# A change to a kernel

A Trainium2 kernel in Tile for eight cores. Each change is traced through the code before it is run; then its result is given, and at the end why.

## The kernel

This version passes the check below.

~~~python
import contextlib
import numpy as np
import ml_dtypes
from concourse import mybir, bass
F32 = mybir.dt.float32
BF = mybir.dt.bfloat16
I32 = mybir.dt.int32
AF = mybir.ActivationFunctionType
ALU = mybir.AluOpType
AX = mybir.AxisListType
W8 = ("core_a", "core_b", "hbm")
NCH = 13
ERF_A = [0.00022905065861350646, 0.0034082910107109506, 0.050955695062380861, 0.18520832239976145, 1.128379143519084]
ERF_B = [-1.1791602954361697e-7, 2.3547966471313185e-5, 0.0010179625278914885, 0.014070470171167667, 0.11098505178285362, 0.49746925110067538, 1.0]
def input_shard_spec():
    return {
        "x": (W8, None, None),
        "ctx_512": (W8, None, None),
        "L0_xattn_Wq": (W8, None),
        "L0_xattn_w_kc_q": (W8, None, None),
        "L0_xattn_w_kc_kv": (W8, None, None),
        "L0_xattn_W_qr": (W8, None, None),
        "L0_xattn_W_kr": (W8, None, None),
        "L0_xattn_Wo": (None, W8),
    }
def _tables():
    inv = 1.0 / 10000.0 ** (np.arange(0, 64, 2, dtype=np.float32) / np.float32(64))
    t = np.arange(1601, dtype=np.float32)
    fr = t[:, None] * inv[None, :]
    sin = np.repeat(np.sin(fr), 2, axis=-1)
    cos = np.repeat(np.cos(fr), 2, axis=-1)
    sgn = np.concatenate([-np.ones(32), np.ones(32)]).astype(np.float32)
    sin = sin * sgn[None]
    ct = np.zeros((128, NCH, 64), np.float32)
    st = np.zeros((128, NCH, 64), np.float32)
    mk = np.zeros((128, NCH), np.float32)
    for p in range(123):
        ct[p] = cos[p * 13:(p + 1) * 13]
        st[p] = sin[p * 13:(p + 1) * 13]
        mk[p] = 1
    ct[123, 11:13] = cos[1599:1601]
    st[123, 11:13] = sin[1599:1601]
    mk[123, 11:13] = 1
    a = np.concatenate([ct[:, :4].reshape(128, -1), st[:, :4].reshape(128, -1), mk], axis=1)
    b = np.concatenate([ct[:, 4:].reshape(128, -1), st[:, 4:].reshape(128, -1)], axis=1)
    return a.astype(ml_dtypes.bfloat16), b.astype(ml_dtypes.bfloat16)
def kernel(tc, ins, outs):
    nc = tc.nc
    V, A, T, G, S = nc.vector, nc.scalar, nc.tensor, nc.gpsimd, nc.sync
    g = lambda n: ins["L0_xattn_" + n]
    f = lambda n: ins["L0_ffn_" + n]
    x, ctx, out = ins["x"], ins["ctx_512"], outs[0]
    ta, tb_ = _tables()
    tabA_d = nc.inline_tensor(ta, name="ropeA")
    tabB_d = nc.inline_tensor(tb_, name="ropeB")
    idn = np.zeros((128, 130), np.float32)
    idn[:, :128] = np.eye(128)
    idn[127, 128] = 1
    id_d = nc.inline_tensor(idn.astype(ml_dtypes.bfloat16), name="ident")
    ET = mybir.EngineType
    RG = [list(range(8))]
    with contextlib.ExitStack() as es:
        cst = es.enter_context(tc.sbuf_pool(name="cst", bufs=1))
        wk = es.enter_context(tc.sbuf_pool(name="wk", bufs=2))
        pp = es.enter_context(tc.sbuf_pool(name="pp", bufs=3))
        psS = es.enter_context(tc.psum_pool(name="psS", bufs=2))
        psA = es.enter_context(tc.psum_pool(name="psA", bufs=1))
        psM = es.enter_context(tc.psum_pool(name="psM", bufs=1))
        psZ = es.enter_context(tc.psum_pool(name="psZ", bufs=1))
        es.enter_context(tc.manual_schedule(engines={ET.PE, ET.DVE, ET.Activation, ET.Pool, ET.SP}))
        def c(name, shape, dt=BF):
            return cst.tile(shape, dt, name=name, tag=name)
        def w(name, shape, dt=F32):
            return wk.tile(shape, dt, name=name, tag=name)
        def pm(name, shape, dt=F32):
            return psM.tile(shape, dt, name=name, tag="m")
        def pz(name, shape, dt=F32):
            return psZ.tile(shape, dt, name=name, tag="z")
        def pS(name, shape, dt=F32):
            return psS.tile(shape, dt, name=name, tag="S")
        aall = c("aall", [128, 8, 256])
        nall = c("nall", [128, 8, 256])
        gall = c("gall", [128, 8, 256])
        evs = [c("every%d" % st, [128, 8, 256]) for st in range(2)]
        cc = es.enter_context(tc.collective(replica_groups=RG, shared_outs=[aall[:], nall[:], gall[:], evs[0][:], evs[1][:]], sems=5))
        s0, s1, s2 = cc.sems[0], cc.sems[1], cc.sems[4]
        ident = c("ident_sb", [128, 130])
        wq = c("wq", [128, 2, 256])
        wkq = c("wkq", [128, 2, 192])
        wqr = c("wqr", [96, 2, 2, 64])
        wkr = c("wkr", [64, 2, 64])
        wkv = c("wkv", [128, 2, 64])
        wo = c("wo", [128, 2, 256])
        xs = c("xs", [128, 2, 256])
        kv = c("kv", [128, NCH, 64])
        tabA = c("tabA", [128, 512 + NCH])
        tabB = c("tabB", [128, 9 * 128])
        warm = c("warm", [128, 512])
        nhalf = c("nhalf", [128, 1], F32)
        V.memset(warm[:], 0.0)
        V.memset(kv[96:128], 0.0)
        V.memset(nhalf[:], -0.5)
        S.dma_start(out=xs[:], in_=x[0, :, :].rearrange("(t p) d -> p t d", p=128))
        S.dma_start(out=wq[:], in_=g("Wq")[:, :].rearrange("(h k) d -> k h d", h=2))
        S.dma_start(out=wkq[:], in_=g("w_kc_q")[:, :, :].rearrange("h k q -> k h q"))
        S.dma_start(out=ident[:], in_=id_d[:, :])
        for a in range(2):
            S.dma_start(out=wqr[:, a], in_=g("W_qr")[:, 96 * a:96 * a + 96, :].rearrange("h q r -> q h r"))
        S.dma_start(out=wkr[:], in_=g("W_kr")[:, :, :].rearrange("h d r -> d h r"))
        ctxv = ctx[0, 0:1599, :].rearrange("(p c) d -> p c d", c=NCH)
        S.dma_start(out=kv[0:123, 0:4], in_=ctxv[:, 0:4, :])
        S.dma_start(out=tabA[:], in_=tabA_d[:, :])
        S.dma_start(out=kv[0:123, 4:13], in_=ctxv[:, 4:13, :])
        S.dma_start(out=kv[123:124, 11:13, :], in_=ctx[0:1, 1599:1601, :])
        S.dma_start(out=tabB[:], in_=tabB_d[:, :])
        S.dma_start(out=wkv[:], in_=g("w_kc_kv")[:, :, :].rearrange("h k d -> k h d"))
        S.dma_start(out=wo[:], in_=g("Wo")[:, :].rearrange("(t p) k -> p t k", p=128))
        gw = c("gw", [128, 2, 256])
        S.dma_start(out=gw[:], in_=f("gate_w")[:, :].rearrange("(c p) n -> p c n", p=128))
        prm = c("prm", [20, 128])
        r0 = 0
        for nm, n in (("in_gamma", 2), ("in_beta", 2), ("agg_b", 2), ("pn_gamma", 2), ("pn_beta", 2), ("d2_b", 2), ("d1_b", 8)):
            S.dma_start(out=prm[r0:r0 + n, :], in_=f(nm)[:].rearrange("(c p) -> c p", p=128))
            r0 += n
        prmT = c("prmT", [128, 20], F32)
        ing, inb, aggb, png, pnb, d2b = [prmT[:, 2 * i:2 * i + 2] for i in range(6)]
        d1b = prmT[:, 12:20]
        def ldb(name):
            t = c("b_" + name, [128, 256])
            S.dma_start(out=t[:], in_=f(name)[:].partition_broadcast(128))
            return t
        aggw = c("aggw", [128, 2, 256])
        S.dma_start(out=aggw[:], in_=f("agg_w")[:, :].rearrange("(c p) n -> p c n", p=128))
        d1w = c("d1w", [128, 2, 1024])
        S.dma_start(out=d1w[:], in_=f("d1_w")[:, :].rearrange("(c p) n -> p c n", p=128))
        d2w = c("d2w", [128, 8, 256])
        S.dma_start(out=d2w[:], in_=f("d2_w")[:, :].rearrange("(j p) n -> p j n", p=128))
        bcw = c("bcw", [128, 2, 256])
        S.dma_start(out=bcw[:], in_=f("bc_w")[:, :].rearrange("(c p) n -> p c n", p=128))
        bcb, gb, og, ob = [ldb(n) for n in ("bc_b", "gate_b", "out_gamma", "out_beta")]
        idf = ident[:, 0:128]
        acc2 = psA.tile([128, 2, 512], F32, name="acc2", tag="acc2")
        accs = [acc2[:, 0, :], acc2[:, 1, :]]
        def fill(n):
            for _ in range(n):
                T.matmul(accs[0], lhsT=warm[:, 0:128], rhs=warm[:], start=True, stop=True)
        fill(6)
        xn = c("xn", [128, 2, 256])
        mvx = c("mvx", [128, 2, 2], F32)
        stx = c("stx", [128, 2, 6], F32)
        rsx = c("rsx", [128, 2], F32)
        eps5 = c("eps5", [128, 1], F32)
        for t in range(2):
            V.bn_stats(stx[:, t, :], xs[:, t, :])
        for t in range(2):
            V.bn_aggr(mvx[:, t, :], stx[:, t, :])
        V.tensor_scalar(rsx[:], mvx[:, :, 1], 1e-5, None, ALU.add)
        G.tensor_tensor(rsx[:], rsx[:], nhalf[:].to_broadcast([128, 2]), ALU.pow)
        kvr = c("kvr", [128, NCH, 66])
        kvp = c("kvp", [128, 14, 64])
        tmp = c("tmp", [128, NCH, 64])
        tmp2 = c("tmp2", [128, NCH, 64])
        kvT = c("kvT", [128, 7, 128])
        q = c("q", [128, 8, 512])
        def rope(c0, c1, tab, base, n_):
            off = (c0 - base) * 64
            m_ = (c1 - c0) * 64
            cos = tab[:, off:off + m_].rearrange("p (c d) -> p c d", d=64)
            sin = tab[:, n_ * 64 + off:n_ * 64 + off + m_].rearrange("p (c d) -> p c d", d=64)
            V.tensor_tensor(tmp[:, c0:c1, 0:32], kv[:, c0:c1, 32:64], sin[:, :, 0:32], ALU.mult)
            V.tensor_tensor(tmp[:, c0:c1, 32:64], kv[:, c0:c1, 0:32], sin[:, :, 32:64], ALU.mult)
            V.tensor_tensor(tmp2[:, c0:c1, :], kv[:, c0:c1, :], cos, ALU.mult)
            V.tensor_tensor(kvp[:, c0:c1, :], tmp[:, c0:c1, :], tmp2[:, c0:c1, :], ALU.add)
        def kvtrans(k0, k1, pool):
            pk = pool("pkv", [128, k1 - k0, 128], BF)
            for k in range(k0, k1):
                T.transpose(pk[:, k - k0, :], kvp[:, 2 * k:2 * k + 2, :].rearrange("p c d -> p (c d)"), idf)
            V.tensor_copy(kvT[:, k0:k1, :], pk[:])
        pt1 = pz("pt1", [96, 2, 256])
        pt2 = pm("pt2", [96, 2, 256])
        for a, pt in ((0, pt1), (1, pt2)):
            for h in range(2):
                T.matmul(pt[:, h, :], lhsT=wkq[:, h, 96 * a:96 * a + 96], rhs=wq[:, h, :], start=(h == 0), stop=True, skip_group_check=True)
        tt_ = c("tt_", [96, 2, 2, 256])
        A.copy(tt_[:, 0], pt1[:])
        for t in range(2):
            V.tensor_scalar(xn[:, t, :], xs[:, t, :], mvx[:, t, 0:1], rsx[:, t:t + 1], ALU.subtract, ALU.mult)
        pw = pS("pw", [128, 256], BF)
        for a in range(2):
            T.transpose(pw[:, 96 * a:96 * a + 96], wqr[:, a].rearrange("q h r -> q (h r)"), ident[0:96, 0:96])
        T.transpose(pw[:, 192:256], wkr[:].rearrange("d h r -> d (h r)"), ident[0:64, 0:64])
        wT = c("wT", [128, 256])
        V.tensor_copy(wT[:], pw[:])
        A.copy(tt_[:, 1, 0], pt2[:, 0])
        V.tensor_copy(tt_[:, 1, 1], pt2[:, 1])
        px = pS("px", [128, 2, 256], BF)
        for t in range(2):
            for dc in range(2):
                T.transpose(px[:, dc, t * 128:(t + 1) * 128], xn[:, t, dc * 128:(dc + 1) * 128], idf)
        pb0, pb1 = pz("pb0", [96, 2, 64]), pm("pb1", [96, 2, 64])
        pbs = [pb0, pb1]
        bT = c("bT", [96, 2, 2, 64])
        for a in range(2):
            for h in range(2):
                T.matmul(pbs[h][:, a, :], lhsT=wT[64 * h:64 * h + 64, 96 * a:96 * a + 96], rhs=wT[64 * h:64 * h + 64, 192:256],
                         start=(a == 0), stop=True, skip_group_check=True)
        A.copy(bT[:, 0], pb0[:])
        V.tensor_copy(bT[:, 1], pb1[:])
        fill(1)
        xnT = c("xnT", [128, 2, 256])
        A.copy(xnT[:, 0], px[:, 0])
        V.tensor_copy(xnT[:, 1], px[:, 1])
        pa = pz("pa", [128, 2, 2, 64])
        n = 0
        for h in range(2):
            for dc in range(2):
                for a in range(2):
                    T.matmul(pa[:, dc, h, :], lhsT=tt_[:, a, h, dc * 128:(dc + 1) * 128], rhs=bT[:, h, a, :],
                             start=(n == 0), stop=(a == 1), skip_group_check=True)
                    n += 1
        amine = c("amine", [128, 2, 2, 64])
        A.copy(amine[:], pa[:])
        rope(0, 4, tabA, 0, 4)
        fill(1)
        kvtrans(0, 2, pm)
        pq = pz("pq0", [128, 2, 256])
        n = 0
        for h in range(2):
            for dc in range(2):
                for du in range(2):
                    T.matmul(pq[64 * du:64 * du + 64, h ^ du, :], lhsT=amine[:, dc, h, :], rhs=xnT[:, dc, :],
                             start=(n == 0), stop=(dc == 1), skip_group_check=True)
                n += 1
        fill(1)
        qv = q[:, 0, :].rearrange("p (t h s) -> p t h s", t=2, h=2)
        pqv = pq[:].rearrange("p h (t s) -> p t h s", t=2)
        A.copy(qv[:, 0], pqv[:, 0])
        V.tensor_copy(qv[:, 1], pqv[:, 1])
        nmine = c("nmine", [128, 256])
        gmine = c("gmine", [128, 256])
        aprm = c("aprm", [128, 8, 2, 2, 64])
        nn = c("nn", [128, 8, 512])
        items = []
        for gi in range(8):
            order = list(range(13)) if gi % 2 == 0 else [13] + list(range(12))
            for n, ch in enumerate(order):
                items.append((gi, ch, n == 0, n == 12))
        steps = [items[i:i + 2] for i in range(0, len(items), 2)]
        def scores(k):
            sp = pS("sp", [128, 2, 512])
            for hf, (gi, ch, _, _) in enumerate(steps[k]):
                T.matmul(sp[:, hf, :], lhsT=kvT[64 * hf:64 * hf + 64, ch // 2, :], rhs=q[64 * hf:64 * hf + 64, gi, :], start=True, stop=True)
            return sp
        sps = {0: scores(0), 1: scores(1)}
        rope(4, 8, tabB, 4, 9)
        rope(8, 13, tabB, 4, 9)
        V.tensor_copy(kvp[:, 13, :], kvp[:, 12, :])
        fill(1)
        kvtrans(2, 4, pm)
        fill(1)
        i0 = cc.remote_dma_broadcast_einops(aall[:], amine[:].rearrange("p a h d -> p (a h d)"), remote_sem=s0, repeat="R p f -> S p R f")
        G.tensor_copy(kvr[:, 0:4, 0:64], kvp[:, 0:4, :])
        G.tensor_copy(kvr[:, 0:NCH, 64:65], tabA[:, 512:512 + NCH].unsqueeze(2))
        pid = G.partition_id()
        slots = [None] + [((pid + j) & 7) for j in range(1, 8)]
        ctxT = c("ctxT", [128, 8, 256])
        ctxl = c("ctxl", [128, 8])
        ql = c("ql", [128, 8, 2])
        xT = c("xT", [128, 2, 256])
        gwc = c("gwc", [128, 2, 256])
        hbc = c("hbc", [128, 256], F32)
        hbcb = c("hbcb", [128, 256])
        onesb = c("onesb", [128, 128])
        ones = c("ones", [128, 128], F32)
        s6s = [c("s6_%d" % i, [128, 9], F32) for i in range(2)]
        woT = c("woT", [128, 2, 256])
        def g_setup():
            cc.wait_inc(s0, i0, acquire=[aall[:]])
            for j in range(1, 8):
                G.tensor_copy(aprm[:, j], aall[:, bass.ds(slots[j], 1), :].rearrange("p o (a h d) -> p (o a) h d", a=2, h=2))
            kvtrans(4, 7, pm)
            yield
            pw_ = pz("pwo", [128, 2, 256], BF)
            for h in range(2):
                for t in range(2):
                    T.transpose(pw_[:, h, t * 128:(t + 1) * 128], wo[:, t, h * 128:(h + 1) * 128], idf)
            V.tensor_copy(woT[:], pw_[:])
            yield
            pn = pz("pn", [128, 256])
            for h in range(2):
                T.matmul(pn[h * 64:(h + 1) * 64, :], lhsT=wkv[:, h, :], rhs=woT[:, h, :], start=True, stop=True, skip_group_check=True)
            V.tensor_copy(nmine[:], pn[:])
            i1 = cc.remote_dma_broadcast_einops(nall[:], nmine[:], remote_sem=s1, repeat="R p f -> S p R f")
            G.tensor_copy(nn[:, 0, 0:256], nmine[:])
            cc.wait_inc(s1, i1, acquire=[nall[:]])
            for j in range(1, 8):
                G.tensor_copy(nn[:, j, 0:256], nall[:, bass.ds(slots[j], 1), :].rearrange("p o n -> p (o n)"))
            yield
            pp_ = pz("pprm", [128, 20], BF)
            T.transpose(pp_[:], prm[:], ident[0:20, 0:20])
            V.tensor_copy(prmT[:], pp_[:])
            V.memset(ones[:], 1.0 / 256.0)
            for s6 in s6s:
                V.memset(s6[:], 0.0)
            V.memset(s6s[0][:, 5:6], 2e-5)
            V.memset(s6s[1][:, 5:6], 2e-6)
            yield
            gb2 = c("gb2", [128, 2, 2])
            V.tensor_copy(gb2[:, :, 0], png)
            V.tensor_copy(gb2[:, :, 1], pnb)
            pcb = pz("pcb", [128, 8, 2])
            n = 0
            for j in range(8):
                for ci in range(2):
                    T.matmul(pcb[:, j, :], lhsT=d1w[:, ci, j * 128:(j + 1) * 128], rhs=gb2[:, ci, :],
                             start=(n == 0), stop=(ci == 1), skip_group_check=True)
                    n += 1
            V.tensor_copy(csn[:], pcb[:, :, 0])
            V.tensor_tensor(bbn[:], pcb[:, :, 1], d1b, ALU.add)
            yield
        csn = c("csn", [128, 8], F32)
        bbn = c("bbn", [128, 8], F32)
        tg = c("tg", [128, 2])
        def g_setup2():
            V.memset(onesb[:], 1.0 / 256.0)
            pnt = pz("pnt", [128, 2, 2, 64])
            for dc in range(2):
                for h in range(2):
                    T.matmul(pnt[:, dc, h, :], lhsT=woT[:, h, dc * 128:(dc + 1) * 128], rhs=wkv[:, h, :], start=(dc + h == 0), stop=True, skip_group_check=True)
            nT = c("nT", [128, 2, 128])
            V.tensor_copy(nT[:], pnt[:].rearrange("p a h d -> p a (h d)"))
            yield
            pcm = pz("pcm", [128, 256])
            for dc in range(2):
                T.matmul(pcm[:], lhsT=onesb[:], rhs=gw[:, dc, :], start=(dc == 0), stop=(dc == 1))
            for dc in range(2):
                V.tensor_tensor(gwc[:, dc, :], gw[:, dc, :], pcm[:], ALU.subtract)
            yield
            pxr = pz("pxr", [128, 2, 256], BF)
            for t in range(2):
                for dc in range(2):
                    T.transpose(pxr[:, dc, t * 128:(t + 1) * 128], xs[:, t, dc * 128:(dc + 1) * 128], idf)
            V.tensor_copy(xT[:], pxr[:])
            yield
            png_ = pz("png_", [128, 256])
            for dc in range(2):
                T.matmul(png_[:], lhsT=nT[:, dc, :], rhs=gwc[:, dc, :], start=(dc == 0), stop=(dc == 1))
            V.tensor_copy(gmine[:], png_[:])
            i2 = cc.remote_dma_broadcast_einops(gall[:], gmine[:], remote_sem=s2, repeat="R p f -> S p R f")
            G.tensor_copy(nn[:, 0, 256:512], gmine[:])
            yield
            cc.wait_inc(s2, i2, acquire=[gall[:]])
            for j in range(1, 8):
                G.tensor_copy(nn[:, j, 256:512], gall[:, bass.ds(slots[j], 1), :].rearrange("p o n -> p (o n)"))
            yield
        def g_q():
            for j in range(1, 8):
                if j == 1:
                    pq = pz("pq", [128, 2, 256])
                    n = 0
                    for h in range(2):
                        for dc in range(2):
                            for du in range(2):
                                T.matmul(pq[64 * du:64 * du + 64, h ^ du, :], lhsT=aprm[:, j, dc, h, :], rhs=xnT[:, dc, :],
                                         start=(n == 0), stop=(dc == 1), skip_group_check=True)
                            n += 1
                    V.tensor_copy(q[:, j, :].rearrange("p (t h s) -> p h t s", t=2, h=2), pq[:].rearrange("p h (t s) -> p h t s", t=2))
                    yield
                    continue
                pq = pz("pq", [128, 256])
                for dc in range(2):
                    T.matmul(pq[:], lhsT=aprm[:, j, dc].rearrange("p h d -> p (h d)"), rhs=xnT[:, dc, :], start=(dc == 0), stop=(dc == 1))
                if j < 4:
                    qd = q[:, j, :].rearrange("p (t h s) -> p t h s", t=2, h=2)
                    V.tensor_copy(qd[:, :, 0], pq[:].rearrange("p (t s) -> p t s", t=2))
                else:
                    g0, sl = 4 + (j - 4) // 2, j % 2
                    qd = q[:, g0:g0 + 3:2, sl * 256:(sl + 1) * 256].rearrange("p t (h s) -> p t h s", h=2)
                    for st in range(2):
                        V.tensor_copy(qd[:, 1 - st, 0], pq[:, st * 128:(st + 1) * 128])
                S.dma_start(out=qd[64:128, :, 1], in_=qd[0:64, :, 0])
                S.dma_start(out=qd[0:64, :, 1], in_=qd[64:128, :, 0])
                yield
        def lnstat(s6, sq):
            ps = pm("pst", [128, 9])
            T.matmul(ps[:], lhsT=ones[:], rhs=s6[:], start=True, stop=True)
            mm = w("mm", [128, 3])
            V.tensor_reduce(mm[:], ps[:].rearrange("p (a b) -> p a b", b=3), AX.X, ALU.add)
            nv = w("nv", [128, 1])
            V.scalar_tensor_tensor(nv[:], mm[:, 0:1], mm[:, 2:3], mm[:, 1:2], ALU.mult, ALU.add)
            rs = w("rsn", [128, 1])
            G.tensor_tensor(rs[:], nv[:], nhalf[:], ALU.pow)
            return mm, nv, rs
        def g_chain():
            plq = pm("plq", [128, 8])
            n = 0
            for j in range(8):
                for dc in range(2):
                    src = amine[:, dc] if j == 0 else aprm[:, j, dc]
                    T.matmul(plq[:, j:j + 1], lhsT=src.rearrange("p h d -> p (h d)"), rhs=xnT[:, dc, 255:256],
                             start=(n == 0), stop=(dc == 1), skip_group_check=True)
                    n += 1
            for h in range(2):
                V.tensor_copy(ql[64 * h:64 * h + 64, :, h], plq[64 * h:64 * h + 64, :])
            S.dma_start(out=ql[64:128, :, 0], in_=ql[0:64, :, 0])
            S.dma_start(out=ql[0:64, :, 1], in_=ql[64:128, :, 1])
            yield
            pls = [pm("pl0", [128, 7, 16]), pz("pl1", [128, 7, 16])]
            for k in range(13):
                hf = k % 2
                T.matmul(pls[hf][:, k // 2, :], lhsT=kvT[64 * hf:64 * hf + 64, k // 2, :], rhs=ql[64 * hf:64 * hf + 64].rearrange("p j h -> p (j h)"),
                         start=(k < 2), stop=True, skip_group_check=True)
            yield
            pl = [c("pl_0", [128, 7, 16]), c("pl_1", [128, 6, 16])]
            A.activation(pl[0][:], pls[0][:], AF.Exp)
            A.activation(pl[1][:], pls[1][:, 0:6, :], AF.Exp)
            pol = pm("pol", [16, 65])
            for k in range(NCH):
                T.matmul(pol[:], lhsT=pl[k % 2][:, k // 2, :], rhs=kvr[:, k, 0:65], start=(k == 0), stop=(k == NCH - 1))
            rl = c("rl", [16, 1], F32)
            V.reciprocal(rl[:], pol[:, 64:65])
            cl = c("cl", [16, 2, 64])
            for du in range(2):
                V.tensor_scalar(cl[:, du, :], pol[:, 0:64], rl[:], None, ALU.mult)
            yield
            pcl = pm("pcl", [128, 16], BF)
            T.transpose(pcl[:], cl[:].rearrange("p a d -> p (a d)"), ident[0:16, 0:16])
            pclv = pcl[:].rearrange("p (g h) -> p g h", h=2)
            V.tensor_copy(ctxl[0:64, :], pclv[0:64, :, 0])
            V.tensor_copy(ctxl[64:128, :], pclv[64:128, :, 1])
            yield
            pxl = pm("pxl", [128, 2])
            n = 0
            for co in range(2):
                for r in range(8):
                    T.matmul(pxl[:, co:co + 1], lhsT=nn[:, r, co * 128:(co + 1) * 128], rhs=ctxl[:, r:r + 1],
                             start=(n == 0), stop=False, skip_group_check=True)
                    n += 1
                T.matmul(pxl[:, co:co + 1], lhsT=xs[:, 1, co * 128:(co + 1) * 128], rhs=ident[:, 128:129],
                         start=False, stop=True, skip_group_check=True)
            xl = s6s[0][:, 0:2]
            V.tensor_copy(xl, pxl[:])
            V.tensor_tensor(s6s[0][:, 3:5], xl, xl, ALU.mult)
            V.tensor_scalar(s6s[0][:, 6:8], xl, -1.0, None, ALU.mult)
            yield
            mm, nv, rs = lnstat(s6s[0], None)
            yl = c("yl", [128, 2], F32)
            v2 = c("v2", [128, 1], F32)
            rs2 = c("rs2", [128, 1], F32)
            V.tensor_scalar(v2[:], nv[:], -1e-5, None, ALU.add)
            V.tensor_scalar(yl[:], xl, mm[:, 0:1], None, ALU.subtract)
            yield
            V.tensor_scalar(v2[:], v2[:], rs[:], rs[:], ALU.mult, ALU.mult)
            V.tensor_scalar(yl[:], yl[:], rs[:], None, ALU.mult)
            V.tensor_scalar(rs2[:], v2[:], 1e-6, None, ALU.add)
            G.tensor_tensor(rs2[:], rs2[:], nhalf[:], ALU.pow)
            V.tensor_tensor(yl[:], yl[:], ing, ALU.mult)
            zb = c("zb", [128, 2])
            yield
            V.scalar_tensor_tensor(zb[:], yl[:], rs2[:], inb, ALU.mult, ALU.add)
            yield
            pth = pm("pth", [128, 2])
            for co in range(2):
                for ci in range(2):
                    T.matmul(pth[:, co:co + 1], lhsT=aggw[:, ci, co * 128:(co + 1) * 128], rhs=zb[:, ci:ci + 1],
                             start=(co + ci == 0), stop=(ci == 1), skip_group_check=True)
            th = s6s[1][:, 0:2]
            def upd():
                V.tensor_tensor(tg[:], th, png, ALU.mult)
                V.tensor_tensor(s6s[1][:, 3:5], th, th, ALU.mult)
                V.tensor_scalar(s6s[1][:, 6:8], th, -1.0, None, ALU.mult)
            V.tensor_tensor(th, pth[:], aggb, ALU.add)
            upd()
            for step in range(4):
                yield
                ps = pm("pst", [128, 24])
                T.matmul(ps[:, 0:9], lhsT=ones[:], rhs=s6s[1][:], start=True, stop=True, skip_group_check=True)
                for j in range(8):
                    for ci in range(2):
                        T.matmul(ps[:, 16 + j:17 + j], lhsT=d1w[:, ci, j * 128:(j + 1) * 128], rhs=tg[:, ci:ci + 1],
                                 start=False, stop=(ci == 1), skip_group_check=True)
                mm = w("mm", [128, 3])
                V.tensor_reduce(mm[:], ps[:, 0:9].rearrange("p (a b) -> p a b", b=3), AX.X, ALU.add)
                thb = w("thb", [128, 2])
                V.tensor_tensor(thb[:], th, d2b, ALU.add)
                nv = w("nv", [128, 1])
                V.scalar_tensor_tensor(nv[:], mm[:, 0:1], mm[:, 2:3], mm[:, 1:2], ALU.mult, ALU.add)
                rs = w("rsn", [128, 1])
                G.tensor_tensor(rs[:], nv[:], nhalf[:], ALU.pow)
                hm = w("hm", [128, 8])
                V.scalar_tensor_tensor(hm[:], csn[:], mm[:, 2:3], ps[:, 16:24], ALU.mult, ALU.add)
                yield
                B = lambda nm: w(nm, [128, 8])
                hh, e, u = B("hh"), B("e"), B("u")
                V.scalar_tensor_tensor(hh[:], hm[:], rs[:], bbn[:], ALU.mult, ALU.add)
                V.tensor_scalar(e[:], hh[:], 0.7071067811865476, 3.7439211627767994, ALU.mult, ALU.min)
                V.tensor_scalar(e[:], e[:], -3.7439211627767994, None, ALU.max)
                V.tensor_tensor(u[:], e[:], e[:], ALU.mult)
                yield
                u2, u4 = B("u2"), B("u4")
                qa, qb, qc, pA, pB = B("qa"), B("qb"), B("qc"), B("pA"), B("pB")
                b0, b1, b2, b3, b4, b5, b6 = ERF_B[::-1]
                a0, a1, a2, a3, a4 = ERF_A[::-1]
                TS = lambda o, i_, m_, a_: V.tensor_scalar(o[:], i_[:], m_, a_, ALU.mult, ALU.add)
                V.tensor_tensor(u2[:], u[:], u[:], ALU.mult)
                TS(qb, u, b3, b2)
                TS(qc, u, b5, b4)
                TS(pB, u, a3, a2)
                V.tensor_tensor(u4[:], u2[:], u2[:], ALU.mult)
                V.tensor_tensor(qb[:], qb[:], u2[:], ALU.mult)
                V.scalar_tensor_tensor(qc[:], u2[:], b6, qc[:], ALU.mult, ALU.add)
                V.scalar_tensor_tensor(pB[:], u2[:], a4, pB[:], ALU.mult, ALU.add)
                TS(qa, u, b1, b0)
                TS(pA, u, a1, a0)
                yield
                V.tensor_tensor(qc[:], qc[:], u4[:], ALU.mult)
                V.tensor_tensor(pB[:], pB[:], u2[:], ALU.mult)
                V.tensor_tensor(qa[:], qa[:], qb[:], ALU.add)
                V.tensor_tensor(pA[:], pA[:], pB[:], ALU.add)
                V.tensor_tensor(qa[:], qa[:], qc[:], ALU.add)
                V.tensor_tensor(pA[:], pA[:], e[:], ALU.mult)
                V.reciprocal(qa[:], qa[:])
                hx = B("hx")
                V.tensor_scalar(hx[:], hh[:], 0.5, None, ALU.mult)
                V.tensor_tensor(pA[:], pA[:], qa[:], ALU.mult)
                hb_ = w("hb_", [128, 8], BF)
                V.scalar_tensor_tensor(hb_[:], pA[:], 1.0, hx[:], ALU.add, ALU.mult)
                yield
                pd = pm("pd", [128, 2])
                n = 0
                for co in range(2):
                    for j in range(8):
                        T.matmul(pd[:, co:co + 1], lhsT=d2w[:, j, co * 128:(co + 1) * 128], rhs=hb_[:, j:j + 1],
                                 start=(n == 0), stop=(j == 7), skip_group_check=True)
                        n += 1
                V.tensor_tensor(th, pd[:], thb[:], ALU.add)
                if step < 3:
                    upd()
            thx = c("thx", [128, 2, 128])
            V.tensor_copy(thx[:], th.unsqueeze(2).to_broadcast([128, 2, 128]))
            yield
            pb = pm("pb", [128, 256])
            for ci in range(2):
                T.matmul(pb[:], lhsT=thx[:, ci, :], rhs=bcw[:, ci, :], start=(ci == 0), stop=(ci == 1))
            V.tensor_tensor(hbc[:], pb[:], bcb[:], ALU.add)
            V.tensor_scalar(hbc[:], hbc[:], 0.5, None, ALU.mult)
            V.tensor_copy(hbcb[:], hbc[:])
            yield
        def finish_group(gi):
            cs = w("cs", [128, 2, 4, 65])
            V.tensor_copy(cs[:].rearrange("p r b d -> p r (b d)"), acc2[:, :, 0:260])
            rc = w("rc", [128, 4])
            V.tensor_tensor(rc[:], cs[:, 0, :, 64], cs[:, 1, :, 64], ALU.add)
            V.reciprocal(rc[:], rc[:])
            return cs, rc
        def norm_group(gi, cs, rc):
            E = V if gi == 7 else G
            cm = w("cm", [128, 4, 64])
            E.tensor_tensor(cm[:], cs[:, 0, :, 0:64], cs[:, 1, :, 0:64], ALU.add)
            cn = w("cn", [128, 4, 64], BF)
            E.tensor_tensor(cn[:], cm[:], rc[:].unsqueeze(2).to_broadcast([128, 4, 64]), ALU.mult)
            return cn
        def do_finish(gi, cn):
            pt = (pz if gi < 5 else pm)("pt", [128, 2, 128], BF)
            for k in range(2):
                T.transpose(pt[:, k, :], cn[:, 2 * k:2 * k + 2, :].rearrange("p a d -> p (a d)"), idf)
            if gi < 4:
                V.tensor_copy(ctxT[:, gi, :].rearrange("p (a d) -> p a d", a=2), pt[:])
            else:
                st = 1 if gi < 6 else 0
                sl = 4 + 2 * (gi % 2)
                V.tensor_copy(ctxT[:, sl:sl + 2, st * 128:(st + 1) * 128], pt[:])
        pzt = {}
        def zslots(st, lo, hi):
            if st not in pzt:
                pzt[st] = pz("pzt", [128, 512])
                z = pzt[st]
                T.matmul(z[:, 0:256], lhsT=idf, rhs=xs[:, st, :], start=True, stop=False, skip_group_check=True)
                for dc in range(2):
                    T.matmul(z[:, 256:512], lhsT=xT[:, dc, st * 128:(st + 1) * 128], rhs=gwc[:, dc, :], start=False, stop=False, skip_group_check=True)
            z = pzt[st]
            for r in range(lo, hi):
                T.matmul(z[:], lhsT=ctxT[:, r, st * 128:(st + 1) * 128], rhs=nn[:, r, :], start=False, stop=(r == 7), skip_group_check=True)
        def g_tail(st):
            z = pzt[st]
            mv = w("mv", [128, 2])
            s_ = w("st_", [128, 6])
            V.bn_stats(s_[:], z[:, 0:256])
            V.bn_aggr(mv[:], s_[:])
            rs = w("rs", [128, 1])
            V.tensor_scalar(rs[:], mv[:, 1:2], 1e-5, None, ALU.add)
            G.tensor_tensor(rs[:], rs[:], nhalf[:], ALU.pow)
            yield
            xc = w("xc", [128, 256])
            V.tensor_scalar(xc[:], z[:, 0:256], mv[:, 0:1], None, ALU.subtract)
            zz = w("zz", [128, 256])
            V.scalar_tensor_tensor(zz[:], z[:, 256:512], rs[:], gb[:], ALU.mult, ALU.add)
            yield
            xb = w("xb", [128, 256])
            V.tensor_tensor(xb[:], z[:, 0:256], ob[:], ALU.add)
            yb = w("yb", [128, 256])
            V.scalar_tensor_tensor(yb[:], xc[:], rs[:], hbc[:], ALU.mult, ALU.add)
            yield
            tz = w("tz", [128, 256], BF)
            A.activation(tz[:], zz[:], AF.Tanh, scale=0.5)
            o = w("o", [128, 256])
            ot = w("ot", [128, 256], BF)
            V.tensor_tensor(ot[:], tz[:], hbcb[:], ALU.mult)
            V.tensor_tensor(o[:], ot[:], yb[:], ALU.add)
            yield
            s2 = w("st_", [128, 6])
            V.bn_stats(s2[:], o[:])
            m2 = w("mv", [128, 2])
            V.bn_aggr(m2[:], s2[:])
            r2 = w("rs", [128, 1])
            V.tensor_scalar(r2[:], m2[:, 1:2], 1e-6, None, ALU.add)
            G.tensor_tensor(r2[:], r2[:], nhalf[:], ALU.pow)
            yield
            wv = w("wv", [128, 256])
            V.scalar_tensor_tensor(wv[:], o[:], m2[:, 0:1], og[:], ALU.subtract, ALU.mult)
            fin = w("fin", [128, 256], BF)
            V.scalar_tensor_tensor(fin[:], wv[:], r2[:], xb[:], ALU.mult, ALU.add)
            sm = cc.sems[2 + st]
            inc = cc.remote_dma_broadcast_einops(evs[st][:], fin[:], remote_sem=sm, repeat="R p f -> S p R f")
            cc.wait_inc(sm, inc, acquire=[evs[st][:]])
            S.dma_start(out=out[:, st * 128:(st + 1) * 128, :].rearrange("r p f -> p r f"), in_=evs[st][:])
            yield
        def g_z(st, lst):
            for lo, hi in lst:
                zslots(st, lo, hi)
                yield
        cns = {}
        G.tensor_copy(kvr[:, 4:8, 0:64], kvp[:, 4:8, :])
        G.tensor_copy(kvr[:, 8:13, 0:64], kvp[:, 8:13, :])
        gens = {"S": g_setup(), "U": g_setup2(), "q": g_q(), "c": g_chain(),
                "z": g_z(1, [(0, 1), (1, 3), (3, 5), (5, 6), (6, 8)]), "t": g_tail(1),
                "y": g_z(0, [(0, 1), (1, 3), (3, 4), (4, 6)])}
        table = {
            0: "S", 1: "q", 2: "Sq", 3: "c", 4: "S", 5: "Sq", 6: "q", 7: "F0c", 8: "c", 9: "cT0q", 10: "q", 11: "c", 12: "c",
            13: "q", 14: "cS", 15: "F1", 16: "c", 17: "cT1", 18: "c", 20: "cU", 21: "cF2", 22: "cU", 23: "cT2", 24: "c", 26: "cU",
            27: "cF3U", 28: "c", 29: "cT3", 30: "c", 31: "U", 32: "c", 33: "cF4", 34: "c", 35: "cT4", 36: "cz", 37: "z",
            38: "c", 39: "cF5z", 40: "cz", 41: "cT5", 42: "cz", 43: "t", 44: "t", 45: "t", 46: "F6t", 47: "ty", 48: "tT6y",
            49: "y", 50: "y",
        }
        def pv_item(k, P, i):
            gi, ch, first, last = steps[k][i]
            kc = 12 if ch == 13 else ch
            for b in range(4):
                ab = b ^ i
                for r in range(2):
                    T.matmul(accs[r][:, ab * 65:ab * 65 + 65], lhsT=P[64 * r:64 * r + 64, i, b * 128:(b + 1) * 128], rhs=kvr[64 * r:64 * r + 64, kc, 0:65],
                             start=(first and b == 0), stop=last, skip_group_check=True)
            if last:
                cns[gi] = finish_group(gi)
        for k in range(len(steps)):
            P = pp.tile([128, 2, 512], BF, name="P", tag="P")
            sp = sps.pop(k)
            A.activation(P[:], sp[:], AF.Exp)
            if k + 2 < len(steps):
                sps[k + 2] = scores(k + 2)
            pv_item(k, P, 0)
            mid = steps[k][0][3]
            if not mid:
                pv_item(k, P, 1)
            ops = iter(table.get(k, ""))
            for ch_ in ops:
                if ch_ == "F":
                    gi = int(next(ops))
                    cns[gi] = norm_group(gi, *cns[gi])
                elif ch_ == "T":
                    gi = int(next(ops))
                    do_finish(gi, cns[gi])
                else:
                    next(gens[ch_])
            if mid:
                pv_item(k, P, 1)
        do_finish(7, norm_group(7, *cns[7]))
        for n_, g_ in gens.items():
            left = sum(1 for _ in g_)
            assert left == 0, (n_, left)
        zslots(0, 6, 8)
        for _ in g_tail(0):
            pass
~~~

## The check

Each version is built for the chip and then run in the instruction-level simulator with its race detector on. The run must end, and the outputs must be finite and agree with the reference within bounds. A version can fail by a data race, a semaphore race, a deadlock, NaN or inf, wrong values, a read of memory that it has not written, or a refusal by the build. The simulator fills memory that was never written with NaN and refuses most reads of bytes that still belong to an earlier tile. Tile gives a tile its slot at its first write; tiles of one tag take their slots in the order in which the code first writes them, while other ready work may be reordered; a deadlock over slots is found when the kernel is built.

## Change 1, to the kernel above

~~~diff
--- before.py
+++ after.py
@@ -44,6 +44,11 @@
     a = np.concatenate([ct[:, :4].reshape(128, -1), st[:, :4].reshape(128, -1), mk], axis=1)
     b = np.concatenate([ct[:, 4:].reshape(128, -1), st[:, 4:].reshape(128, -1)], axis=1)
     return a.astype(ml_dtypes.bfloat16), b.astype(ml_dtypes.bfloat16)
+def _pad_mask():
+    m = np.zeros((1, NCH, 128), np.float32)
+    m[0, :, 123:] = -1e30
+    m[0, 11:13, 123] = 0
+    return m.reshape(1, NCH * 128).astype(ml_dtypes.bfloat16)
 def kernel(tc, ins, outs):
     nc = tc.nc
     V, A, T, G, S = nc.vector, nc.scalar, nc.tensor, nc.gpsimd, nc.sync
@@ -56,6 +61,7 @@
     idn = np.zeros((128, 130), np.float32)
     idn[:, :128] = np.eye(128)
     idn[127, 128] = 1
+    neg_d = nc.inline_tensor(_pad_mask(), name="padmask")
     id_d = nc.inline_tensor(idn.astype(ml_dtypes.bfloat16), name="ident")
     ET = mybir.EngineType
     RG = [list(range(8))]
@@ -81,8 +87,9 @@
         aall = c("aall", [128, 8, 256])
         nall = c("nall", [128, 8, 256])
         gall = c("gall", [128, 8, 256])
-        evs = [c("every%d" % st, [128, 8, 256]) for st in range(2)]
-        cc = es.enter_context(tc.collective(replica_groups=RG, shared_outs=[aall[:], nall[:], gall[:], evs[0][:], evs[1][:]], sems=5))
+        evs = [c("every%d" % st, [128, 8, 258 - 2 * st]) for st in range(2)]
+        evf = c("everyf", [128, 8, 512])
+        cc = es.enter_context(tc.collective(replica_groups=RG, shared_outs=[aall[:], nall[:], gall[:], evs[0][:], evs[1][:], evf[:]], sems=6))
         s0, s1, s2 = cc.sems[0], cc.sems[1], cc.sems[4]
         ident = c("ident_sb", [128, 130])
         wq = c("wq", [128, 2, 256])
@@ -97,9 +104,11 @@
         tabB = c("tabB", [128, 9 * 128])
         warm = c("warm", [128, 512])
         nhalf = c("nhalf", [128, 1], F32)
+        onesc = c("onesc", [128, 1])
         V.memset(warm[:], 0.0)
         V.memset(kv[96:128], 0.0)
         V.memset(nhalf[:], -0.5)
+        G.memset(onesc[:], 1.0)
         S.dma_start(out=xs[:], in_=x[0, :, :].rearrange("(t p) d -> p t d", p=128))
         S.dma_start(out=wq[:], in_=g("Wq")[:, :].rearrange("(h k) d -> k h d", h=2))
         S.dma_start(out=wkq[:], in_=g("w_kc_q")[:, :, :].rearrange("h k q -> k h q"))
@@ -321,6 +330,10 @@
         csn = c("csn", [128, 8], F32)
         bbn = c("bbn", [128, 8], F32)
         tg = c("tg", [128, 2])
+        sums = c("sums", [128, 8, 4], F32)
+        oks = c("oks", [128, 2, 32], F32)
+        okb = c("okb", [128, 1])
+        flag = c("flag", [1, 1], I32)
         def g_setup2():
             V.memset(onesb[:], 1.0 / 256.0)
             pnt = pz("pnt", [128, 2, 2, 64])
@@ -429,11 +442,13 @@
             V.tensor_copy(ctxl[0:64, :], pclv[0:64, :, 0])
             V.tensor_copy(ctxl[64:128, :], pclv[64:128, :, 1])
             yield
+            yield from g_thought(lambda r: ctxl[:, r:r + 1])
+        def g_thought(col):
             pxl = pm("pxl", [128, 2])
             n = 0
             for co in range(2):
                 for r in range(8):
-                    T.matmul(pxl[:, co:co + 1], lhsT=nn[:, r, co * 128:(co + 1) * 128], rhs=ctxl[:, r:r + 1],
+                    T.matmul(pxl[:, co:co + 1], lhsT=nn[:, r, co * 128:(co + 1) * 128], rhs=col(r),
                              start=(n == 0), stop=False, skip_group_check=True)
                     n += 1
                 T.matmul(pxl[:, co:co + 1], lhsT=xs[:, 1, co * 128:(co + 1) * 128], rhs=ident[:, 128:129],
@@ -550,8 +565,8 @@
             cs = w("cs", [128, 2, 4, 65])
             V.tensor_copy(cs[:].rearrange("p r b d -> p r (b d)"), acc2[:, :, 0:260])
             rc = w("rc", [128, 4])
-            V.tensor_tensor(rc[:], cs[:, 0, :, 64], cs[:, 1, :, 64], ALU.add)
-            V.reciprocal(rc[:], rc[:])
+            V.tensor_tensor(sums[:, gi], cs[:, 0, :, 64], cs[:, 1, :, 64], ALU.add)
+            V.reciprocal(rc[:], sums[:, gi])
             return cs, rc
         def norm_group(gi, cs, rc):
             E = V if gi == 7 else G
@@ -560,7 +575,7 @@
             cn = w("cn", [128, 4, 64], BF)
             E.tensor_tensor(cn[:], cm[:], rc[:].unsqueeze(2).to_broadcast([128, 4, 64]), ALU.mult)
             return cn
-        def do_finish(gi, cn):
+        def do_finish(gi, cn, ctxT=ctxT):
             pt = (pz if gi < 5 else pm)("pt", [128, 2, 128], BF)
             for k in range(2):
                 T.transpose(pt[:, k, :], cn[:, 2 * k:2 * k + 2, :].rearrange("p a d -> p (a d)"), idf)
@@ -571,7 +586,7 @@
                 sl = 4 + 2 * (gi % 2)
                 V.tensor_copy(ctxT[:, sl:sl + 2, st * 128:(st + 1) * 128], pt[:])
         pzt = {}
-        def zslots(st, lo, hi):
+        def zslots(st, lo, hi, ctxT=ctxT):
             if st not in pzt:
                 pzt[st] = pz("pzt", [128, 512])
                 z = pzt[st]
@@ -581,7 +596,7 @@
             z = pzt[st]
             for r in range(lo, hi):
                 T.matmul(z[:], lhsT=ctxT[:, r, st * 128:(st + 1) * 128], rhs=nn[:, r, :], start=False, stop=(r == 7), skip_group_check=True)
-        def g_tail(st):
+        def g_tail(st, slow=None):
             z = pzt[st]
             mv = w("mv", [128, 2])
             s_ = w("st_", [128, 6])
@@ -590,6 +605,11 @@
             rs = w("rs", [128, 1])
             V.tensor_scalar(rs[:], mv[:, 1:2], 1e-5, None, ALU.add)
             G.tensor_tensor(rs[:], rs[:], nhalf[:], ALU.pow)
+            if st == 0 and slow is None:
+                sv = sums[:].rearrange("p g b -> p (g b)")
+                V.tensor_scalar(oks[:, 0], sv, 1e30, None, ALU.is_le)
+                V.scalar_tensor_tensor(oks[:, 1], sv, 1e-30, oks[:, 0], ALU.is_ge, ALU.mult)
+                V.tensor_reduce(okb[:], oks[:, 1], AX.X, ALU.min)
             yield
             xc = w("xc", [128, 256])
             V.tensor_scalar(xc[:], z[:, 0:256], mv[:, 0:1], None, ALU.subtract)
@@ -618,12 +638,17 @@
             yield
             wv = w("wv", [128, 256])
             V.scalar_tensor_tensor(wv[:], o[:], m2[:, 0:1], og[:], ALU.subtract, ALU.mult)
-            fin = w("fin", [128, 256], BF)
-            V.scalar_tensor_tensor(fin[:], wv[:], r2[:], xb[:], ALU.mult, ALU.add)
+            fin = w("fin%d" % st, [128, 258 - 2 * st], BF) if slow is None else slow[:, st]
+            if st == 0 and slow is None:
+                V.tensor_copy(fin[:, 256:258], okb[:].to_broadcast([128, 2]))
+            V.scalar_tensor_tensor(fin[:, 0:256], wv[:], r2[:], xb[:], ALU.mult, ALU.add)
+            if slow is not None:
+                yield
+                return
             sm = cc.sems[2 + st]
             inc = cc.remote_dma_broadcast_einops(evs[st][:], fin[:], remote_sem=sm, repeat="R p f -> S p R f")
             cc.wait_inc(sm, inc, acquire=[evs[st][:]])
-            S.dma_start(out=out[:, st * 128:(st + 1) * 128, :].rearrange("r p f -> p r f"), in_=evs[st][:])
+            S.dma_start(out=out[:, st * 128:(st + 1) * 128, :].rearrange("r p f -> p r f"), in_=evs[st][:, :, 0:256])
             yield
         def g_z(st, lst):
             for lo, hi in lst:
@@ -681,3 +706,63 @@
         zslots(0, 6, 8)
         for _ in g_tail(0):
             pass
+        okr = c("okr", [128, 1])
+        V.tensor_reduce(okr[:], evs[0][:, :, 256], AX.X, ALU.min)
+        pf = pm("pf", [1, 1])
+        T.matmul(pf[:], lhsT=okr[:], rhs=onesc[:], start=True, stop=True)
+        V.tensor_scalar(flag[:], pf[:], 127.5, None, ALU.is_lt)
+        bad = nc.values_load(flag[0:1, 0:1], min_val=0, max_val=1)
+        with tc.If(bad > 0, preferred_fallthrough_block=False):
+            negm = c("negm", [1, NCH * 128])
+            S.dma_start(out=negm[:], in_=neg_d[:, :])
+            one1 = c("one1", [1, 128])
+            V.memset(one1[:], 1.0)
+            cnF = c("cnF", [128, 16, 128])
+            qF = c("qF", [128, 256])
+            PF = c("PF", [128, NCH, 128])
+            PT = c("PT", [128, NCH, 128])
+            mxs = c("mxs", [128, 4], F32)
+            qflat = q[:].rearrange("p g n -> p (g n)")
+            with tc.For_i(0, 16, 1) as it:
+                V.tensor_copy(qF[:], qflat[:, bass.ds(it * 256, 256)])
+                for b in range(2):
+                    sA, sB = pS("sA", [128, 8, 128]), pS("sB", [128, 8, 128])
+                    for lo in range(0, NCH, 4):
+                        t_ = (sA, sB)[lo // 8]
+                        hi = min(lo + 4, NCH)
+                        T.matmul(t_[:, lo % 8:lo % 8 + hi - lo, :].rearrange("p c l -> p (c l)"), lhsT=one1[:], rhs=negm[:, lo * 128:hi * 128], start=True, stop=False, skip_group_check=True)
+                    for ch in range(NCH):
+                        hf = ch % 2
+                        bb = b ^ hf
+                        T.matmul((sA, sB)[ch // 8][:, ch % 8, :], lhsT=qF[64 * hf:64 * hf + 64, bb * 128:(bb + 1) * 128], rhs=kvT[64 * hf:64 * hf + 64, ch // 2, :],
+                                 start=False, stop=True, skip_group_check=True)
+                    V.tensor_reduce(mxs[:, 0:1], sA[:].rearrange("p c l -> p (c l)"), AX.X, ALU.max)
+                    V.tensor_reduce(mxs[:, 1:2], sB[:, 0:5].rearrange("p c l -> p (c l)"), AX.X, ALU.max)
+                    V.tensor_tensor(mxs[:, 2:3], mxs[:, 0:1], mxs[:, 1:2], ALU.max)
+                    V.tensor_scalar(mxs[:, 2:3], mxs[:, 2:3], -1.0, None, ALU.mult)
+                    A.activation(PF[:, 0:8], sA[:], AF.Exp, bias=mxs[:, 2:3])
+                    A.activation(PF[:, 8:13], sB[:, 0:5], AF.Exp, bias=mxs[:, 2:3])
+                    tA, tB = pm("tA", [128, 8, 128], BF), pz("tB", [128, 8, 128], BF)
+                    for ch in range(NCH):
+                        T.transpose((tA, tB)[ch // 8][:, ch % 8, :], PF[:, ch, :], idf)
+                    V.tensor_copy(PT[:, 0:8], tA[:])
+                    V.tensor_copy(PT[:, 8:13], tB[:, 0:5])
+                    for ch in range(NCH):
+                        T.matmul(accs[0][:, 0:65], lhsT=PT[:, ch, :], rhs=kvr[:, ch, 0:65], start=(ch == 0), stop=(ch == NCH - 1))
+                    V.reciprocal(mxs[:, 3:4], accs[0][:, 64:65])
+                    V.tensor_scalar(cnF[:, bass.ds(it, 1), b * 64:(b + 1) * 64].rearrange("p o d -> p (o d)"), accs[0][:, 0:64], mxs[:, 3:4], None, ALU.mult)
+            ctxF = c("ctxF", [128, 8, 256])
+            for gi in range(8):
+                do_finish(gi, cnF[:, 2 * gi:2 * gi + 2, :].rearrange("p a (e d) -> p (a e) d", e=2), ctxT=ctxF)
+            for _ in g_thought(lambda r: ctxF[:, r, 255:256]):
+                pass
+            pzt.clear()
+            finF = c("finF", [128, 2, 256])
+            for st in (1, 0):
+                zslots(st, 0, 8, ctxT=ctxF)
+                for _ in g_tail(st, slow=finF):
+                    pass
+            iF = cc.remote_dma_broadcast_einops(evf[:], finF[:].rearrange("p t d -> p (t d)"), remote_sem=cc.sems[5], repeat="R p f -> S p R f")
+            cc.wait_inc(cc.sems[5], iF, acquire=[evf[:]])
+            for st in range(2):
+                S.dma_start(out=out[:, st * 128:(st + 1) * 128, :].rearrange("r p f -> p r f"), in_=evf[:, :, st * 256:(st + 1) * 256])
~~~

### Trace

1. Hunks in order.
- `_pad_mask`, `neg_d`: a DRAM constant [1, 1664] in bf16.
- `evs[0]` becomes [128, 8, 258] and `evs[1]` stays at 256. `evf` is [128, 8, 512]. The collective gets six sems.
- `onesc` is [128, 1], set by `G.memset`.
- New tiles `sums` [128,8,4], `oks` [128,2,32], `okb`, `flag`.
- `g_chain` is split, and `g_thought(col)` takes its second half.
- `finish_group` writes the denominators to `sums[:, gi]`.
- `do_finish` and `zslots` take a `ctxT` argument; `g_tail` takes `slow`.
- `fin` gets tags `fin0` (258) and `fin1` (256); columns 256:258 of `fin0` carry `okb`. The output store reads `evs[st][:, :, 0:256]`.
- New end: `okr`, `pf` (tag m), `flag`, `values_load`, then a conditional slow path using tags S, m, z, `accs[0]`, new `cst` tiles and `cc.sems[5]`.

2. Does the generator split alter the number of `next` calls? The old code yielded after the `ctxl` copies and went on to `pxl`. The new code yields there and then runs `yield from g_thought(...)`, whose first segment begins at `pxl`. The same segments follow, so `table` still meets the same yields and `assert left == 0` sees the same count. `g_thought` is bound before any `next(gens["c"])`. It reads `nn`, `xs`, `s6s`, `tg`, `csn` and `bbn` by closure. `col(r)` gives `ctxl[:, r:r+1]`, the old operand.

3. `sums`. Step 6 (items 12 and 13) ends group 0 and writes `sums[:,0]` as [128,4] from two [128,4] slices of `cs`; group 3 writes row 3; group 7 writes row 7 at step 51. `V.reciprocal(rc[:], sums[:, gi])` reads it on the same engine, a read after write that Tile tracks and guards. Could `g_tail(0)` read an unwritten row? It starts after the main loop and after `zslots(0, 6, 8)`, when all eight rows exist. The fast `g_tail(1)` skips the test because `st == 0` is false.

4. Flag arithmetic. `sv` is [128,32]. `oks[:,0]` is 1 where the sum is at most 1e30. `oks[:,1]` is (sum at least 1e-30) times that. The minimum over 32 columns is 0 or 1, exact in bf16. Would ordinary inputs fail the bounds? A row sums 1601 exponentials without a maximum subtracted, and the earlier kernel reaches finite outputs with them. The range spans natural logarithms of about -69 to +69. The drawn values are not printed, but sums outside it would need very large scores. Every flag is expected to be 1.

5. Are both columns of the flag sent, and all bytes of `fin0` written? `V.tensor_copy(fin[:, 256:258], okb[:].to_broadcast([128, 2]))` writes 256 and 257, and the final `scalar_tensor_tensor` writes 0:256. The broadcast sends 258 elements, 516 bytes, into each [128, 258] row, and `evs[0]` holds eight such rows. Shapes agree for both `st`. The HBM store takes 0:256 of each row, 512 contiguous bytes.

6. Does the Vector read of `evs[0]` wait for the remote data? `cc.wait_inc(sm, inc, acquire=[evs[st][:]])` precedes `V.tensor_reduce(okr[:], evs[0][:, :, 256], ...)`. The acquire names the entire tile, so the reduction depends on it as the store does. Both only read, and `evs[0]` receives once, so no later remote write meets the read.

7. The reduction writes bf16, as does the one into `okb`. Could the builder's low-precision check refuse them? Both use `ALU.min`, which selects a value and accumulates nothing. The printed lines do not show whether that check looks at the operator, so a small risk remains.

8. `pf` is [1,1] in fp32: `lhsT=okr` [128,1], `rhs=onesc` [128,1], both bf16, start and stop set. Good flags give 128. `is_lt 127.5` gives 0 into the int32 `flag`, read from PSUM by VectorE, which may read it. `onesc` is written by GpSimd into SBUF well before. Tag m has one slot; its earlier owner, the `pt` of `do_finish(7, ...)`, has been copied out. No cyclic claim arises.

9. Branch agreement. Each core receives all eight flag columns and takes the minimum, so all cores derive the same `bad`. A broadcast on `sems[5]` cannot be entered by only some of them. With `bad` 0, `evf` is neither written nor read, and `sems[5]` gets neither an increment nor a wait.

10. The slow branch must still build. PSUM: `sA` and `sB`, [128,8,128] in fp32, take 4096 bytes, or two banks each, in the two S slots. `tA` and `tB` in bf16 take 2048 bytes, one bank each. The total stays 4+2+1+1 = 8 banks. Mask matmuls at `lo` = 0, 4, 8, 12: columns 0:512 of `sA`, 512:1024 of `sA`, 0:512 of `sB`, 512:640 of `sB`; each lies in one bank. The chunk matmuls use `start=False` on columns already opened by the mask. Chunk 0 uses partitions 0:64 for both operands, chunk 1 uses 64:128, chunk 12 uses 0:64 with `kvT` index 6.

11. Dynamic slices: `it * 256` ends at 3840+256 = 4096, the width of `qflat`; `bass.ds(it, 1)` ends at 15 of 16. For `do_finish`, gi = 7 gives `cnF[:, 14:16, :]` as [128,4,64], the shape of `cn`. `mxs[:, 2:3]` is an fp32 per-partition bias. `finF[:, st]` is [128,256], and `evf` rows are 512 wide.

12. Slots in the branch. The repeated `c("yl")`, `c("thx")` and others reuse one-slot tags whose old tiles have no later reader. `pzt.clear()` makes `zslots(1, ...)` take a fresh z tile, read through by `g_tail(1, slow=finF)` before `zslots(0, ...)` claims the slot. In PSUM `g_thought` claims only tag m. No old tile is read after its successor is first written.

13. Space. New unconditional bytes are about 8192 + 32 + small tiles and another `fin` tag with two slots. The branch adds about 3328×3 + 4096×2 + 512 + 1024 + small, near 20 KB. Large existing `cst` tiles sum to roughly 90 KB, `wk` to under 30 KB and `pp` to 6 KB, so the total is near 155 KB. The Trainium skill's "SBUF — State Buffer" puts the usable size near 208 KiB per partition, so the gap is large.

14. Does `values_load` read `flag` before VectorE has written it? `flag` is a tile and the load is issued under Tile, which adds the semaphores. The second write of `out` lies in the branch after the first store, in tracked DRAM, and is skipped with `bad` 0. The inner handling of `If` and `For_i` under manual scheduling is not printed.

15. Weighing. No certain fault was found. The riskiest new access is the Vector read of `evs[0][:, :, 256]`, closed by `cc.wait_inc(sm, inc, acquire=[evs[st][:]])`. Remaining risk lies in the builder: bf16 `min` reductions and a remote broadcast inside an `If`. The forecast is that the branch builds, stays untaken, and the outputs match those of the kernel before the change.

Verdict before the run: it passes the check (chance of passing: 71 in 100).

### Result

The version passed the check.

## Why change 1 passed

A near version read memory that it had not written, or went out of bounds:

~~~text
concourse.bass_interp.WorkerFailure: Worker process crashed during simulation: 1 (exit code 1), 2 (exit code 1), 3 (exit code 1), 4 (exit code 1), 5 (exit code 1), 6 (exit code 1), 7 (exit code 1), 8 (exit code 1)
Worker 1 raised RuntimeError: Attempt to read data for sbuf tensor fin0_2215 (id: 270) accessed memory that's partially uninitialized
(The other workers' errors are in this exception's `raised`, and on stderr.)
~~~

From that version to this one:

~~~diff
--- before.py
+++ after.py
@@ -641,5 +641,5 @@
             fin = w("fin%d" % st, [128, 258 - 2 * st], BF) if slow is None else slow[:, st]
             if st == 0 and slow is None:
-                V.tensor_copy(fin[:, 256:257], okb[:])
+                V.tensor_copy(fin[:, 256:258], okb[:].to_broadcast([128, 2]))
             V.scalar_tensor_tensor(fin[:, 0:256], wv[:], r2[:], xb[:], ALU.mult, ALU.add)
             if slow is not None:
~~~

The change widens the tile that the first-half tail broadcasts: `fin` for `st == 0` is now [128, 258], and `cc.remote_dma_broadcast_einops(evs[st][:], fin[:], ...)` reads all 258 columns. `V.scalar_tensor_tensor(fin[:, 0:256], ...)` fills only 256 of them, so columns 256 and 257 depend on one line: `V.tensor_copy(fin[:, 256:258], okb[:].to_broadcast([128, 2]))`. It writes both. The near version wrote `fin[:, 256:257]` only; column 257 stayed unwritten, the send read it, and the message names `fin0_2215` as "partially uninitialized". That nothing uses column 257 on arrival does not matter, because the source read itself is refused.

The received flag is then read by `V.tensor_reduce(okr[:], evs[0][:, :, 256], AX.X, ALU.min)`. `cc.wait_inc` executes nothing by itself; it makes this core's later accesses of `evs[0]` wait for the count, and `acquire=[evs[st][:]]` covers the whole tile, the flag column included. Every core reduces the same eight columns, so all reach the same `bad`. With good flags `pf` is 128, `is_lt 127.5` gives 0, and the outputs come from the unchanged path. The rule on unwritten bytes comes from the message and the stated check; the wait rule is a settled fact of the tools.

On a chip. No chip run of this version is shown, and a pass in the simulator leaves that open.

The trace in hindsight. The forecast was right. Step 5 decided it: it counted columns 256 and 257 and the 258 sent, the exact point where the near version failed; step 6 closed the read of the flag.

Step 13 holds. The five shared buffers were 20480 bytes, and `q`, `nn`, `aprm`, `ctxT`, `d1w`, `d2w` add 32768; the other printed `cst` tiles add about 39 KB, so the sum is near 92 KB and the room is ample.

Step 9 is false where it says that with `bad` 0 "`sems[5]` gets neither an increment nor a wait". When one arm announces a count and the other does not, the join pads the other arm up to the largest total, and the end of the kernel waits for every announced count. The arms therefore agree on `cc.sems[5]` because the join pads it, although the broadcast itself is skipped.

Step 7 left the bf16 `min` reductions open and step 14 the handling of `If` and `For_i`; the result settles that both build. Step 4 guessed at the size of the sums, since the inputs are not printed. The run does not state which way the branch went.

To carry over. When a tile that a broadcast sends whole is widened to carry a flag, check that every added column is written before the send, padding included, and that the receiver's read of the flag falls under the acquire of the receiving buffer.
